# A change to a kernel

A Trainium2 kernel in raw Bass. Each change is traced through the code before it is run; then its result is given, and at the end why.

## The inputs

From the reference program:

~~~python
kernel_name = 'mk_adj_preln_d1_adj_256_ce24c2'
_drawn_inputs = setup_inputs
def setup_inputs(seed: int = 0):
    np.random.seed(seed)
    _w = jnp.asarray
    def _rec_inputs():
        import jax
        import jax.numpy as jnp
        _gk = jax.random.key(seed)
        x = -0.000929 + 1 * jax.random.normal(jax.random.fold_in(_gk, 1), (8192, 256), jnp.float32)
        _a = jax.random.bernoulli(jax.random.fold_in(_gk, 2), 0.000488281, (8192, 8192))
        adj = _a.astype(jnp.int32)
        return x, adj
    x, adj = _rec_inputs()
    def _L0_gnn_setup():
        import jax, jax.numpy as jnp
        import numpy as np
        N, IN_F, H, D = (4096, 256, 4, 64)
        NEG_SLOPE = 0.2
        key = jax.random.key(seed)
        ks = jax.random.split(key, 8)
        s_w = 1.0 / np.sqrt(H * D)
        s_u = 1.0
        return {'inputs': jax.random.normal(ks[0], (N, IN_F), jnp.float32), 'adj_mat': jax.random.randint(ks[1], (N, N), 0, 2, jnp.int32), 'weight': jax.random.normal(ks[2], (IN_F, H * D), jnp.float32) * s_w, 'weight_u': jax.random.normal(ks[3], (H, D, 1), jnp.float32) * s_u, 'weight_v': jax.random.normal(ks[4], (H, D, 1), jnp.float32) * s_u, 'bias': jax.random.normal(ks[5], (1, H * D), jnp.float32) * s_w, 'proj_w': jax.random.normal(ks[6], (H * D, IN_F), jnp.float32) * (1.0 / np.sqrt(IN_F)), 'proj_b': jax.random.normal(ks[7], (H * D,), jnp.float32) * (1.0 / np.sqrt(IN_F))}
    _L0_gnn_all = _L0_gnn_setup()
    _L0_gnn_in = {k: v for k, v in _L0_gnn_all.items() if k in ('weight', 'weight_u', 'weight_v', 'bias', 'proj_w', 'proj_b', )}
    del _L0_gnn_all
    return {
        "x": x,
        "adj": adj,
        "L0_gnn_weight": _L0_gnn_in["weight"],
        "L0_gnn_weight_u": _L0_gnn_in["weight_u"],
        "L0_gnn_weight_v": _L0_gnn_in["weight_v"],
        "L0_gnn_bias": _L0_gnn_in["bias"],
        "L0_gnn_proj_w": _L0_gnn_in["proj_w"],
        "L0_gnn_proj_b": _L0_gnn_in["proj_b"],
    }
def setup_inputs(seed=0):
    import zlib
    import numpy as np
    out = dict(_drawn_inputs(seed))
    spreads = {}
    factors = {}
    for name, (base, spread) in spreads.items():
        noise = np.random.default_rng([zlib.crc32(name.encode()), seed]).standard_normal(out[name].shape)
        drawn = base * np.exp(spread * noise) if base else spread * noise
        out[name] = jnp.asarray(drawn.astype(out[name].dtype))
    for name, factor in factors.items():
        out[name] = (out[name] * factor).astype(out[name].dtype)
    return out
~~~

## The kernel

This version passes the check below. Parts that the changes do not touch are left out, as marked.

~~~python
from contextlib import ExitStack
import concourse.bass as bass
from concourse import mybir
ALU = mybir.AluOpType
ACT = mybir.ActivationFunctionType
F32 = mybir.dt.float32
BF16 = mybir.dt.bfloat16
I32 = mybir.dt.int32
U32 = mybir.dt.uint32
AX_X = mybir.AxisListType.X
P = 128
SLOTS = 16
OWN = 5
SPILL = SLOTS - OWN
BLOCKS = OWN + 1
BITS = 8
LOAD = 4
UNITS = 4
HELD = 6
GS = 2
ALONE = 4
RING = 3
FIRST = 16
LAST = 16383
NEG = -1e30
SLOPE = 0.2
EPS = 1e-5
class Steps:
    def __init__(self, sem):
        self.sem, self.n = sem, 0
    def __call__(self, ins):
        ins.then_inc(self.sem, 1)
        self.n += 1
        return self.n
def gat_kernel(nc, x, adj, weight, weight_u, weight_v, bias, proj_wT, proj_b, out):
    N, D = x.shape
    H, HD = weight_u.shape[0], weight_u.shape[1]
    HF = H * HD
    KC = D // P
    TILES = N // P
    WORDS = N // BITS
    ROWS_STEP = P // BITS
    UT = BITS // UNITS
    BANKS = WORDS // 512
    CANDS = 64
    SEG = WORDS // (CANDS // 8)
    ROW = HF + H
    LOADS = TILES // LOAD
    assert 2 * N - 1 == LAST and LOADS == FIRST
    groups = [(t, GS) for t in range(0, TILES - ALONE, GS)] + [(t, 1) for t in range(TILES - ALONE, TILES)]
    G = len(groups)
    counts = [2, 1] * (G // 2 - 2) + [1] * (ALONE - 1)
    counts += [0] * (G + 2 - len(counts))
    assert sum(counts) == TILES - FIRST
    picks = [list(range(FIRST + sum(counts[:g]), FIRST + sum(counts[:g + 1]))) for g in range(G + 2)]
    for g in range(1, G):
        assert FIRST + sum(counts[:g]) >= groups[g][0] + groups[g][1]
    gathers = [sum(BLOCKS * groups[q][1] for q in range(g % RING, g + 1, RING)) for g in range(G)]
    R_OFF, R_ROW, R_F2, R_F1 = SLOTS, SLOTS + 1, SLOTS + 2, SLOTS + 2 + H
    REC = R_F1 + H
    SENT = R_F1 - OWN
    E_OFF, E_ROW, E_F2 = R_OFF - OWN, R_ROW - OWN, R_F2 - OWN
    with ExitStack() as ctx:
        def sb(name, shape, dt=F32):
            return ctx.enter_context(nc.sbuf_tensor(name, shape, dt))
        def ps(name, shape):
            return ctx.enter_context(nc.psum_tensor(name, shape, F32))
        def sem(name):
            return ctx.enter_context(nc.semaphore(name))
        table = nc.dram_tensor("support_table", (N, ROW), F32, kind="Internal").ap()
        adj_raw = sb("adj_raw", [P, HELD, UT, WORDS], I32)
        base = sb("base", [P, TILES, HF])
        record = sb("record", [P, TILES, REC])
        seg_top = sb("seg_top", [P, CANDS // 8])
        spilled = sb("spilled", [P, TILES], BF16)
        out_tile = sb("out_tile", [P, 4, HF])
        WIDE = RING * GS * BLOCKS * ROW
        att = sb("att", [P, WIDE])
        gathered = att[:, :].rearrange("p (r b k c) -> p r b k c", r=RING, b=GS, k=BLOCKS)
        XN = 2 * LOAD * D
        x_in = att[:, 0:XN].rearrange("p (b i d) -> p b i d", b=2, i=LOAD)
        xhat = att[:, XN:2 * XN].rearrange("p (b i d) -> p b i d", b=2, i=LOAD)
        SN = 2 * 2 * LOAD * ROW
        stage = att[:, 2 * XN:2 * XN + SN].rearrange("p (b h i c) -> p b h i c", b=2, h=2, i=LOAD)
        assert 2 * XN + SN <= WIDE
        uv_tmp = out_tile[:].rearrange("p (q c) d -> p q c d", q=2)
        ident = sb("ident", [P, P])
        ones_f = sb("ones_f", [P, 1])
        ones_b = sb("ones_b", [P, 1], BF16)
        before = sb("before", [P, P], BF16)
        minus_mid = sb("minus_mid", [P, P], BF16)
        w_all = sb("w_all", [P, KC, 2, ROW])
        uv_row = sb("uv_row", [P, 2, HF])
        bias_row = sb("bias_row", [P, HF])
        projb_row = sb("projb_row", [P, HF])
        eps_col = sb("eps_col", [P, 1])
        pack_w = sb("pack_w", [P, BITS, P], BF16)
        pack_i = sb("pack_i", [P, 1], I32)
        pack_blk = sb("pack_blk", [P, ROWS_STEP])
        ones_row = sb("ones_row", [2, P], BF16)
        place = sb("place", [2, WORDS], BF16)
        place_hi = sb("place_hi", [2, WORDS], BF16)
        bit_mask = sb("bit_mask", [P, BITS], I32)
        bit_code = sb("bit_code", [P, BITS], I32)
# ... lines 105 to 123 left out
        held = sb("held", [P, GS, SPILL])
        slot_pen = sb("slot_pen", [P, RING, GS, SPILL])
        mid = sb("mid", [P, GS])
        reach = sb("reach", [P, GS])
# ... lines 128 to 133 left out
        slot_nbr = sb("slot_nbr", [P, GS, SPILL])
        edge_nbr = sb("edge_nbr", [P, GS])
        idx = sb("idx", [P, RING, GS, BLOCKS], U32)
        score = sb("score", [P, GS, BLOCKS, H])
        void = sb("void", [P, GS, BLOCKS, H])
# ... lines 139 to 153 left out
        ps_words = [ps_words0, ps_two]
        ps_proj = [ps_agg, ps_two[:].rearrange("p (k e) -> p k e", k=2)]
        ps_t = [ps_list, ps_score]
        ps_row = ps_score[:, 0:GS * SPILL * H].rearrange("p (b k h) -> p b k h", b=GS, k=SPILL)
        ps_ref = ps_score[:, 256:256 + GS * H].rearrange("p (b h) -> p b h", b=GS)
        ps_rec = ps_list[:, 64:64 + GS * SENT].rearrange("p (b r) -> p b r", b=GS)
        def buffer_of(t):
            return 0 if t <= FIRST else (t - FIRST) % 2
        s_w_in = sem("weights_in")
        s_uv_mul = sem("weight_uv_products")
        s_uv = sem("weight_uv_ready")
        s_pool_const = sem("pool_constants")
        s_dve_const = sem("dve_constants")
        s_x_in = [sem(f"x_in{b}") for b in range(2)]
# ... lines 168 to 192 left out
        s_idx_spill = sem("spill_indices_ready")
        s_gather = [sem(f"rows_gathered{b}") for b in range(RING)]
        s_score = sem("slot_scores_ready")
        s_row = sem("row_scores_ready")
# ... lines 197 to 218 left out
        d_part = sem("dense_partial_product")
        d_acc = sem("dense_accumulated")
        d_tail = sem("dense_tail_chain")
        d_out = sem("dense_out_ready")
        d_stored = sem("dense_out_stored")
        adj_low = adj_raw[:].rearrange("p u s e -> p (u s e)").bitcast(mybir.dt.float8e4).rearrange(
            "p (u s e o) -> p u s e o", u=HELD, s=UT, o=4)[:, :, :, :, 0]
        dn_adj = adj_raw[:, 0:UNITS].rearrange("p u s e -> p (u s e)")
        dn_adjf = att[:, 0:P]
        dn_diag, dn_s, dn_zero, dn_e, dn_eT = (
            att[:, P + q * H * P:P + (q + 1) * H * P].rearrange("p (h m) -> p h m", h=H) for q in range(5))
        dn_rest = att[:, P + 5 * H * P:]
        dn_acc = dn_rest[:, 0:HF]
        dn_sup = dn_rest[:, HF:2 * HF]
        dn_max, dn_part, dn_ref, dn_den, dn_rden = (
            dn_rest[:, 2 * HF + q * H:2 * HF + (q + 1) * H] for q in range(5))
        dn_ones = dn_rest[:, 3 * HF:3 * HF + P]
        ps_f1 = ps_words0[:, 0:H * P].rearrange("p (h m) -> p h m", h=H)
        ps_eT = ps_words0[:, 512:512 + H * P].rearrange("p (h m) -> p h m", h=H)
        adj_v = adj.rearrange("(T u s n) (m e) -> T u (n m) s e", u=UNITS, s=UT, n=ROWS_STEP, m=BITS)
        x_v = x.rearrange("(g i p) d -> g p i d", i=LOAD, p=P)
        table_v = table.rearrange("(g i p) d -> g p i d", i=LOAD, p=P)
        out_v = out.rearrange("(t p) d -> t p d", p=P)
        adj_rows = adj.rearrange("(t p) m -> t p m", p=P)
        table_rows = table[:, 0:HF].rearrange("(t p) d -> t p d", p=P)
        POOL_CONSTS = 22
        W_LOADS = 2 * KC + 4
        block = ctx.enter_context(nc.Block())
        @block.sync
        def _(sp):
            def load_x(g):
                if g >= 2:
                    sp.wait_ge(s_xhat, LOAD * (g - 1))
                    sp.wait_ge(s_basev, LOAD * (g - 1))
                sp.dma_start(x_in[:, g % 2], x_v[g]).then_inc(s_x_in[g % 2], 16)
            def load_adj(t):
                for u in range(UNITS):
                    n = UNITS * t + u
                    if n >= HELD:
                        sp.wait_ge(s_adj_used, n - HELD + 1)
                    sp.dma_start(adj_raw[:, n % HELD], adj_v[t, u]).then_inc(s_adj_in[n % HELD], 16)
            load_x(0)
            for dst, src in ((uv_row[:, 0, :], weight_u.rearrange("h d o -> o (h d)")),
                             (uv_row[:, 1, :], weight_v.rearrange("h d o -> o (h d)")),
                             (bias_row[:, :], bias),
                             (projb_row[:, :], proj_b.rearrange("(o d) -> o d", o=1))):
                sp.dma_start(dst, src.to_broadcast([P, HF])).then_inc(s_w_in, 16)
            for c in range(KC):
                sp.dma_start(w_all[:, c, 0, 0:HF], proj_wT[c * P:(c + 1) * P, :]).then_inc(s_w_in, 16)
                sp.dma_start(w_all[:, c, 1, 0:HF], weight[c * P:(c + 1) * P, :]).then_inc(s_w_in, 16)
            load_adj(0)
            load_x(1)
# ... lines 271 to 279 left out
            with sp.If(sp.value_load(flag[0:1, 0:1], min_val=0, max_val=1) > 0):
                with sp.Fori(0, TILES) as i:
                    sp.wait_ge(d_init, i + 1)
                    sp.dma_start(dn_adj, adj_rows[i]).then_inc(d_adj_in, 16)
                    with sp.Fori(0, TILES) as c:
                        sp.wait_ge(d_acc, TILES * i + c + i + 1)
                        sp.dma_start(dn_sup, table_rows[c]).then_inc(d_sup_in, 16)
                    sp.wait_ge(d_out, i + 1)
                    sp.dma_start(out_v[i], out_tile[:, 0, :]).then_inc(d_stored, 16)
                sp.wait_ge(d_stored, 16 * TILES)
        @block.tensor
        def _(pe):
            def transposes(t):
                pe.wait_ge(s_xhat, t + 1)
                if t >= 2:
                    pe.wait_ge(s_hT, t - 1)
                for c in range(KC):
                    mm = nc.tensor.transpose(ps_t[t % 2][:, c * P:(c + 1) * P],
                                             xhat[:, t // LOAD % 2, t % LOAD, c * P:(c + 1) * P], ident[:])
                mm.then_inc(s_xT, 1)
            def project(t):
                pe.wait_ge(s_hT, t + 1)
                if t >= 2:
                    pe.wait_ge(s_staged, t - 1)
                for half in range(2):
                    for c in range(KC):
                        mm = nc.tensor.matmul(ps_proj[t % 2][:, half, 0:ROW], hT[:, t % 2, c * P:(c + 1) * P],
                                              w_all[:, c, half, :], start=(c == 0), stop=(c == KC - 1))
                mm.then_inc(s_proj, 1)
            def pack_places(t):
                if buffer_of(t) == 1 and t == FIRST + 1:
                    pe.wait_ge(s_staged, TILES)
                elif t > 0:
                    pe.wait_ge(s_words_seen, t if t <= FIRST else t - 1)
                for k in range(BANKS):
                    nc.tensor.matmul(ps_words[buffer_of(t)][:, k * 512:(k + 1) * 512], ones_row[:],
                                     place[:, k * 512:(k + 1) * 512], start=True, stop=False)
            def pack_unit(t, u):
                n = UNITS * t + u
                pe.wait_ge(s_adj_in[n % HELD], 16 * (n // HELD + 1))
                for s in range(UT):
                    for k in range(BANKS):
                        mm = nc.tensor.matmul(ps_words[buffer_of(t)][:, k * 512:(k + 1) * 512],
                                              pack_w[:, u * UT + s, :], adj_low[:, n % HELD, s, k * 512:(k + 1) * 512],
                                              start=False, stop=(u == UNITS - 1 and s == UT - 1))
                mm.then_inc(s_adj_used, 1)
            pe.wait_ge(s_pool_const, POOL_CONSTS)
            pe.wait_ge(s_dve_const, 10)
            pack_places(0)
# ... lines 329 to 342 left out
            def offsets(g):
                first, size = groups[g]
                pe.wait_ge(s_spilled, g + 1)
                if g > 0:
                    pe.wait_ge(s_rec_sb, g)
                nc.tensor.matmul(ps_list[:, 0:size], before[:], spilled[:, first:first + size], start=True, stop=True)
                nc.tensor.matmul(ps_list[:, GS:GS + size], minus_mid[:], spilled[:, first:first + size],
                                 start=True, stop=True).then_inc(s_offset, 1)
            def edge_records(g):
                first, size = groups[g]
                pe.wait_ge(s_onehot, g + 1)
                pe.wait_ge(s_filed, g + 1)
                for b in range(size):
                    mm = nc.tensor.matmul(ps_rec[:, b], onehot[:, g % 2, b], record[:, first + b, OWN:R_F1],
                                          start=True, stop=True)
                mm.then_inc(s_rec, 1)
            def row_scores(g):
                pe.wait_ge(s_score, g + 1)
                for b in range(groups[g][1]):
                    mm = nc.tensor.matmul(ps_row[:, b].rearrange("p k h -> p (k h)"), onehotT[:, g % 2, b],
                                          score_slot[:, b].rearrange("p k h -> p (k h)"), start=True, stop=True)
                mm.then_inc(s_row, 1)
            def edge_refs(g):
                pe.wait_ge(s_ref, g + 1)
                for b in range(groups[g][1]):
                    mm = nc.tensor.matmul(ps_ref[:, b], onehot[:, g % 2, b], row_ref[:, b], start=True, stop=True)
                mm.then_inc(s_refe, 1)
            def aggregate(g):
                first, size = groups[g]
                if g > 0:
                    pe.wait_ge(s_out, first)
                for b in range(size):
                    pe.wait_ge(s_weighted, first + b + 1)
                    for k in range(BLOCKS):
                        mm = nc.tensor.matmul(ps_agg[:, b, 0:ROW], ident[:] if k < OWN else onehotT[:, g % 2, b],
                                              gathered[:, g % RING, b, k], start=(k == 0), stop=(k == BLOCKS - 1))
                    mm.then_inc(s_agg, 1)
            pe.wait_ge(s_staged, TILES)
# ... lines 381 to 411 left out
                def spread_f1(n):
                    pe.wait_ge(d_diag, n + 1)
                    nc.tensor.matmul(ps_f1, dn_ones, dn_diag, start=True, stop=True).then_inc(d_f1, 1)
# ... lines 415 to 421 left out
                            mm = nc.tensor.transpose(ps_eT[:, h, :], dn_e[:, h, :], ident[:])
                        mm.then_inc(d_expT, 1)
                        pe.wait_ge(d_sup_in, 16 * (TILES * i + c + 1))
                        pe.wait_ge(d_expT_sb, TILES * i + c + 1)
                        for h in range(H):
                            mm = nc.tensor.matmul(ps_agg[:, 0, h * HD:(h + 1) * HD], dn_eT[:, h, :],
                                                  dn_sup[:, h * HD:(h + 1) * HD], start=True, stop=True)
                        mm.then_inc(d_part, 1)
        @block.scalar
        def _(act):
            step = Steps(s_act)
            def deviation(g):
                act.wait_ge(s_stats, g + 1)
                nc.scalar.activation(std[:], mean_var[:, :, 1], ACT.Sqrt, bias=eps_col[:, 0:1]).then_inc(s_std, 1)
            def transposed(t):
                act.wait_ge(s_xT, t + 1)
                if t >= 2:
                    act.wait_ge(s_proj, t - 1)
                nc.scalar.activation(hT[:, t % 2, :], ps_t[t % 2][:, 0:KC * P], ACT.Relu).then_inc(s_hT, 1)
            def staged(t):
                act.wait_ge(s_proj, t + 1)
                nc.scalar.activation(stage[:, t // LOAD % 2, :, t % LOAD, :], ps_proj[t % 2][:, :, 0:ROW],
                                     ACT.Copy).then_inc(s_staged, 1)
            act.wait_ge(s_dve_const, 10)
            deviation(0)
            for g in range(LOADS):
                for q in range(LOAD + 1):
                    if q < LOAD:
                        transposed(LOAD * g + q)
                    if q == 1 and g >= 2:
                        act.wait_ge(s_based, LOAD * (g - 1))
                        act.wait_ge(s_rows_out[g % 2], 16 * (g // 2))
                    if q > 0:
                        staged(LOAD * g + q - 1)
                    if q == 2 and g + 1 < LOADS:
                        deviation(g + 1)
                act.wait_ge(s_staged, LOAD * (g + 1))
                act.dma_start(table_v[g], stage[:, g % 2, 1]).then_inc(s_rows_out[g % 2], 16)
            def clear(g):
                size = groups[g][1]
                if g >= RING:
                    last, n = groups[g - RING]
                    act.wait_ge(s_agg, last + n)
                nc.scalar.activation(gathered[:, g % RING, 0:size, :, HF:],
                                     row_no[:, 0:size * BLOCKS * H].rearrange("p (b k h) -> p b k h", b=size, k=BLOCKS),
                                     ACT.Copy, scale=0.0, bias=NEG).then_inc(s_cleared, 1)
            def distances(g):
                first, size = groups[g]
                act.wait_ge(s_spilled, g + 1)
                if g > 0:
                    act.wait_ge(s_onehot, g)
                nc.scalar.activation(reach[:, 0:size], spilled[:, first:first + size], ACT.Square, scale=0.5)
                nc.scalar.activation(slot_pen[:, g % RING, 0:size], held[:, 0:size], ACT.Copy, scale=-NEG,
                                     bias=NEG).then_inc(s_slot_pen, 1)
                act.wait_ge(s_offset, g + 1)
                n = step(nc.scalar.activation(mid[:, 0:size], ps_list[:, GS:GS + size], ACT.Copy))
                nc.scalar.activation(record[:, first:first + size, R_OFF], ps_list[:, 0:size],
                                     ACT.Copy).then_inc(s_filed, 1)
                act.wait_ge(s_act, n)
                for b in range(size):
                    last = nc.scalar.activation(distance[:, b], edge_odd[:], ACT.Square, scale=0.5,
                                                bias=mid[:, b:b + 1])
                last.then_inc(s_distance, 1)
            def record_edges(g):
                size = groups[g][1]
                act.wait_ge(s_rec, g + 1)
                if g >= 2:
                    act.wait_ge(s_score, g - 1)
                nc.scalar.activation(edge_rec[:, g % 2, 0:size], ps_rec[:, 0:size], ACT.Copy).then_inc(s_rec_sb, 1)
            def exponential(g):
                size = groups[g][1]
                act.wait_ge(s_shifted, g + 1)
                for b in range(size):
                    last = nc.scalar.activation(gathered[:, g % RING, b, :, HF:], shifted[:, b], ACT.Exp)
                last.then_inc(s_exp, 1)
            def store_out(g):
                first, size = groups[g]
                for t in range(first, first + size):
                    act.wait_ge(s_out, t + 1)
                    act.dma_start(out_v[t], out_tile[:, t % 4, :]).then_inc(s_stored[t % 4], 16)
            for b in range(2):
                act.wait_ge(s_rows_out[b], 16 * (LOADS // 2))
            act.wait_ge(s_xhat, TILES)
            act.wait_ge(s_xT, TILES)
            act.wait_ge(s_based, TILES)
            for g in range(RING):
                clear(g)
            distances(0)
            for g in range(G + 2):
                if g < G:
                    record_edges(g)
                if RING <= g + 1 < G:
                    clear(g + 1)
                if 0 < g <= G:
# ... lines 516 to 518 left out
                if g + 1 < G:
                    distances(g + 1)
            act.wait_ge(s_flag, 1)
            with act.If(act.value_load(flag[0:1, 0:1], min_val=0, max_val=1) > 0):
                with act.Fori(0, TILES * TILES) as n:
                    act.wait_ge(d_shift, n + 1)
                    nc.scalar.activation(dn_e, dn_s, ACT.Exp).then_inc(d_exp, 1)
                    act.wait_ge(d_expT, n + 1)
                    nc.scalar.activation(dn_eT, ps_eT, ACT.Copy).then_inc(d_expT_sb, 1)
        @block.gpsimd
        def _(pool):
            ramp = dict(allow_small_or_imprecise_dtypes=True)
            const = Steps(s_pool_const)
            const(pool.memset(pack_blk[:], 1.0))
            const(pool.iota(pack_i[:], [[0, 1]], base=0, channel_multiplier=1))
            const(pool.iota(place[:], [[0, WORDS // 256], [1, 256]], base=0, channel_multiplier=0, **ramp))
            const(pool.iota(place_hi[:], [[256, WORDS // 256], [0, 256]], base=0, channel_multiplier=0, **ramp))
            pool.wait_ge(s_pool_const, const.n)
            const(pool.affine_select(pack_blk[:], pack_blk[:], [[-BITS, ROWS_STEP]], ALU.is_ge, 0.0, base=0,
                                     channel_multiplier=1))
            const(pool.affine_select(place[:], place[:], [[0, WORDS]], ALU.is_ge, 0.0, base=0, channel_multiplier=-1))
            const(pool.affine_select(place_hi[:], place_hi[:], [[0, WORDS]], ALU.is_ge, 0.0, base=-1,
                                     channel_multiplier=1))
            pool.wait_ge(s_pool_const, const.n)
            const(pool.affine_select(pack_blk[:], pack_blk[:], [[BITS, ROWS_STEP]], ALU.is_ge, 0.0, base=BITS - 1,
                                     channel_multiplier=-1))
            const(pool.tensor_tensor(place[:], place[:], place_hi[:], ALU.add))
            const(pool.memset(ident[:], 0.0))
            const(pool.memset(before[:], 1.0))
            const(pool.iota(bit_ramp[:], [[1, BITS]], base=WORDS.bit_length() - 1, channel_multiplier=0))
            const(pool.iota(bit_code[:], [[-WORDS, BITS]], base=LAST, channel_multiplier=0))
            pool.wait_ge(s_pool_const, const.n)
            const(pool.affine_select(ident[:], ident[:], [[-1, P]], ALU.not_equal, 1.0, base=0, channel_multiplier=1))
            const(pool.affine_select(before[:], before[:], [[1, P]], ALU.is_gt, 0.0, base=0, channel_multiplier=-1))
            const(pool.iota(edge_odd[:], [[2, P]], base=1, channel_multiplier=0, **ramp))
            const(pool.iota(edge_at[:], [[0, 1]], base=0, channel_multiplier=1, **ramp))
            const(pool.iota(slot_no[:], [[1, SPILL]], base=0, channel_multiplier=0, **ramp))
            const(pool.iota(row_no[:], [[1, P]], base=1, channel_multiplier=0, **ramp))
            const(pool.iota(record[:, :, R_ROW], [[0, TILES]], base=1, channel_multiplier=1, **ramp))
            const(pool.memset(att[:, 2 * XN + SN:], 0.0))
            pool.wait_ge(s_w_in, 16 * W_LOADS)
            const(pool.tensor_tensor(bias_row[:], bias_row[:], projb_row[:], ALU.add))
            assert const.n == POOL_CONSTS
            pool.wait_ge(s_pool_const, POOL_CONSTS)
            for t in range(TILES):
                g, q = t // LOAD, t % LOAD
                if q == 0:
                    pool.wait_ge(s_x_in[g % 2], 16 * (g // 2 + 1))
                pool.tensor_tensor(base[:, t], x_in[:, g % 2, q, :], bias_row[:], ALU.add).then_inc(s_basev, 1)
                pool.wait_ge(s_staged, t + 1)
                pool.tensor_copy(record[:, t, R_F2:].rearrange("p (a h) -> p a h", a=2), stage[:, g % 2, :, q, HF:])
                pool.wait_ge(s_basev, t + 1)
                pool.tensor_tensor(base[:, t], base[:, t], stage[:, g % 2, 0, q, 0:HF], ALU.add).then_inc(s_based, 1)
            for b in range(2):
                pool.wait_ge(s_rows_out[b], 16 * (LOADS // 2))
            def gather(g, b, k):
                pool.indirect_dma_start(gathered[:, g % RING, b, k, :], None, table,
                                        bass.IndirectOffsetOnAxis(idx[:, g % RING, b, k:k + 1], 0),
                                        bounds_check=N - 1, oob_is_err=False).then_inc(s_gather[g % RING], 16)
            def gather_own(g):
                pool.wait_ge(s_idx_own, g + 1)
                pool.wait_ge(s_cleared, g + 1)
                for b in range(groups[g][1]):
                    for k in range(OWN):
                        gather(g, b, k)
            def gather_spill(g):
                pool.wait_ge(s_idx_spill, g + 1)
                for b in range(groups[g][1]):
                    gather(g, b, OWN)
            for g in range(G):
                gather_own(g)
                gather_spill(g)
        @block.vector
        def _(dve):
            v = nc.vector
            step = Steps(s_dve)
            const = Steps(s_dve_const)
            def after(n):
                dve.wait_ge(s_dve, n)
            const(v.memset(eps_col[:], EPS))
# ... lines 599 to 603 left out
            const(v.memset(seg_top[:], 0.0))
            dve.wait_ge(s_pool_const, 14)
            dve.wait_ge(s_dve_const, 7)
            v.tensor_tensor(bit_mask[:], bit_one[:], bit_ramp[:], ALU.logical_shift_left)
# ... lines 608 to 613 left out
            for s in range(BITS):
                last = v.tensor_scalar(pack_w[:, s, s * ROWS_STEP:(s + 1) * ROWS_STEP], pack_blk[:],
                                       pack_i[:].bitcast(F32)[:, 0:1], None, ALU.mult)
            const(last)
            dve.wait_ge(s_pool_const, POOL_CONSTS)
            const(v.scalar_tensor_tensor(minus_mid[:], ident[:], -0.5, before[:], ALU.mult, ALU.subtract))
            dve.wait_ge(s_w_in, 16 * W_LOADS)
            for q in range(2):
                for c in range(KC):
                    v.tensor_tensor(uv_tmp[:, q, c], w_all[:, c, 1, 0:HF], uv_row[:, q, :],
                                    ALU.mult).then_inc(s_uv_mul, 1)
            dve.wait_ge(s_uv_mul, 2 * KC)
            for q in range(2):
                for c in range(KC):
                    v.tensor_reduce(w_all[:, c, 1 - q, HF:], uv_tmp[:, q, c].rearrange("p (h d) -> p h d", h=H), AX_X,
                                    ALU.add).then_inc(s_uv, 1)
            const(v.tensor_copy(missed[:, 3:4], ones_f[:]))
            assert const.n == 10
            def pick_words(t, at):
                ps = ps_words[buffer_of(t)]
                dve.wait_ge(s_adj_used, UNITS * (t + 1))
                for s in range(CANDS // 8):
                    last = v.max(cand[:, s * 8:(s + 1) * 8], ps[:, s * SEG:(s + 1) * SEG])
                last.then_inc(s_words_seen, 1)
                dve.wait_ge(s_words_seen, t + 1)
                v.tensor_tensor(seg_top[:], seg_top[:], cand[:, 7::8], ALU.max)
                after(step(v.max(words[:, at, 0:8], cand[:])))
                after(step(v.match_replace(cand_rest[:], words[:, at, 0:8], cand[:], 0.0)))
                return step(v.max(words[:, at, 8:16], cand_rest[:]))
            def split_words(first, size, n):
# ... lines 644 to 652 left out
                after(step(v.scalar_tensor_tensor(codes[:, 0:size].rearrange("p b e -> p (b e)"),
                                                  marks[:, 0:k].rearrange("p k b -> p (k b)"), 0.0,
                                                  codes_i[:, 0:k].rearrange("p k b -> p (k b)"), ALU.is_gt, ALU.mult)))
                for b in range(size):
                    t = first + b
                    after(step(v.max(record[:, t, 0:8], codes[:, b])))
                    after(step(v.match_replace(codes_rest[:], record[:, t, 0:8], codes[:, b], 0.0)))
                    n = step(v.max(record[:, t, 8:16], codes_rest[:]))
                return n
            for g in range(LOADS):
# ... lines 663 to 668 left out
                for q in range(LOAD):
                    last = v.bn_aggr(mean_var[:, q, :], stats[:, q, :])
                last.then_inc(s_stats, 1)
                dve.wait_ge(s_stats, g + 1)
                dve.wait_ge(s_std, g + 1)
                after(step(v.reciprocal(rstd[:], std[:])))
                if g >= 2:
                    dve.wait_ge(s_xT, LOAD * (g - 1))
                for q in range(LOAD):
                    v.tensor_scalar(xhat[:, g % 2, q, :], x_in[:, g % 2, q, :], mean_var[:, q, 0:1],
                                    rstd[:, q:q + 1], ALU.subtract, ALU.mult).then_inc(s_xhat, 1)
                picked = split_words(g, 1, pick_words(g, 0))
            def list_own(g):
                first, size = groups[g]
                after(picked)
                if g > 0:
                    dve.wait_ge(s_slot_pen, g)
                nbr = record[:, first:first + size, 0:SLOTS]
                n = step(v.tensor_single_scalar(held[:, 0:size], nbr[:, :, OWN:], 0.0, ALU.is_gt))
                if g >= RING:
                    dve.wait_ge(s_gather[g % RING], 16 * gathers[g - RING])
                v.tensor_scalar(idx[:, g % RING, 0:size, 0:OWN], nbr[:, :, 0:OWN], -1.0, float(LAST), ALU.mult,
                                ALU.add).then_inc(s_idx_own, 1)
                after(n)
                with nc.allow_low_precision(reason="counts up to 11 are exact"):
                    v.tensor_reduce(spilled[:, first:first + size], held[:, 0:size], AX_X,
                                    ALU.add).then_inc(s_spilled, 1)
            def one_hot(g):
                size = groups[g][1]
                dve.wait_ge(s_distance, g + 1)
                for b in range(size):
                    last = v.tensor_scalar(onehot[:, g % 2, b], distance[:, b], reach[:, b:b + 1], None, ALU.is_lt)
                last.then_inc(s_onehot, 1)
            def list_spill(g):
                size = groups[g][1]
                rec = edge_rec[:, g % 2, 0:size]
                hot = slot_hot[:, g % 2, 0:size]
                dve.wait_ge(s_rec_sb, g + 1)
                after(step(v.tensor_scalar(edge_slot[:, 0:size], rec[:, :, E_OFF], -1.0, edge_at[:, 0:1], ALU.mult,
                                           ALU.add)))
                after(step(v.tensor_tensor(hot, slot_no[:].unsqueeze(1).to_broadcast([P, size, SPILL]),
                                           edge_slot[:, 0:size].unsqueeze(2).to_broadcast([P, size, SPILL]),
                                           ALU.is_equal)))
                after(step(v.tensor_tensor(slot_nbr[:, 0:size], hot, rec[:, :, 0:SPILL], ALU.mult)))
                after(step(v.tensor_reduce(edge_nbr[:, 0:size], slot_nbr[:, 0:size], AX_X, ALU.add)))
                v.tensor_scalar(idx[:, g % RING, 0:size, OWN], edge_nbr[:, 0:size], -1.0, float(LAST), ALU.mult,
                                ALU.add).then_inc(s_idx_spill, 1)
                for b in range(size):
                    v.tensor_scalar(onehotT[:, g % 2, b], row_no[:], rec[:, b, E_ROW:E_ROW + 1], None, ALU.is_equal)
            def scores(g):
                first, size = groups[g]
                rows = gathered[:, g % RING, 0:size]
                sc, vd = score[:, 0:size], void[:, 0:size]
                dve.wait_ge(s_gather[g % RING], 16 * gathers[g])
                f2 = record[:, first:first + size, R_F2:R_F1]
                v.tensor_tensor(sc[:, :, 0:OWN], rows[:, :, 0:OWN, HF:],
                                f2.unsqueeze(2).to_broadcast([P, size, OWN, H]), ALU.add)
                after(step(v.tensor_tensor(sc[:, :, OWN], rows[:, :, OWN, HF:],
                                           edge_rec[:, g % 2, 0:size, E_F2:], ALU.add)))
                flat = sc.rearrange("p b k h -> p (b k h)")
                after(step(v.scalar_tensor_tensor(flat, flat, SLOPE, flat, ALU.mult, ALU.max)))
                vflat = vd.rearrange("p b k h -> p (b k h)")
                after(step(v.tensor_single_scalar(vflat, flat, 0.0, ALU.is_equal)))
                own = row_score[:, 0:size, 0:OWN].rearrange("p b k h -> p b (k h)")
                v.scalar_tensor_tensor(own, vd[:, :, 0:OWN].rearrange("p b k h -> p b (k h)"), NEG,
                                       sc[:, :, 0:OWN].rearrange("p b k h -> p b (k h)"), ALU.mult, ALU.add)
                after(step(v.scalar_tensor_tensor(sc[:, :, OWN], vd[:, :, OWN], NEG, sc[:, :, OWN], ALU.mult,
                                                  ALU.add)))
                v.tensor_tensor(score_slot[:, 0:size],
                                slot_hot[:, g % 2, 0:size].unsqueeze(3).to_broadcast([P, size, SPILL, H]),
                                sc[:, :, OWN].unsqueeze(2).to_broadcast([P, size, SPILL, H]),
                                ALU.mult).then_inc(s_score, 1)
            def row_maximum(g):
                size = groups[g][1]
                dve.wait_ge(s_row, g + 1)
                dve.wait_ge(s_slot_pen, g + 1)
                after(step(v.tensor_tensor(row_score[:, 0:size, OWN:], ps_row[:, 0:size],
                                           slot_pen[:, g % RING, 0:size].unsqueeze(3).to_broadcast(
                                               [P, size, SPILL, H]), ALU.add)))
                after(step(v.tensor_reduce(row_max[:, 0:size], row_score[:, 0:size].rearrange("p b k h -> p b h k"),
                                           AX_X, ALU.max)))
                flat = row_max[:, 0:size].rearrange("p b h -> p (b h)")
                v.scalar_tensor_tensor(row_ref[:, 0:size].rearrange("p b h -> p (b h)"), flat, 0.1 * NEG, flat,
                                       ALU.is_gt, ALU.mult).then_inc(s_ref, 1)
            def shift(g):
                size = groups[g][1]
                dve.wait_ge(s_ref, g + 1)
                if g > 0:
                    dve.wait_ge(s_exp, g)
                v.tensor_tensor(shifted[:, 0:size, 0:OWN], row_score[:, 0:size, 0:OWN],
                                row_ref[:, 0:size].unsqueeze(2).to_broadcast([P, size, OWN, H]), ALU.subtract)
                dve.wait_ge(s_refe, g + 1)
                v.tensor_tensor(shifted[:, 0:size, OWN], score[:, 0:size, OWN], ps_ref[:, 0:size],
                                ALU.subtract).then_inc(s_shifted, 1)
            def weigh(g):
                dve.wait_ge(s_exp, g + 1)
                for b in range(groups[g][1]):
                    rows = gathered[:, g % RING, b]
                    r = rows[:, :, 0:HF].rearrange("p k (h d) -> p k h d", h=H)
                    v.tensor_tensor(r, r, rows[:, :, HF:].unsqueeze(3).to_broadcast([P, BLOCKS, H, HD]),
                                    ALU.mult).then_inc(s_weighted, 1)
            def output(g):
                first, size = groups[g]
                dve.wait_ge(s_agg, first + size)
                after(step(v.tensor_single_scalar(denom[:, 0:size], ps_agg[:, 0:size, HF:ROW], 0.5, ALU.max)))
                after(step(v.reciprocal(rdenom[:, 0:size], denom[:, 0:size])))
                for b in range(size):
# ... lines 776 to 778 left out
                    for h in range(H):
                        cols = slice(h * HD, (h + 1) * HD)
                        last = v.scalar_tensor_tensor(out_tile[:, t % 4, cols], ps_agg[:, b, cols],
                                                      rdenom[:, b, h:h + 1], base[:, t, cols], ALU.mult, ALU.add)
                    last.then_inc(s_out, 1)
            dve.wait_ge(s_based, TILES)
            list_own(0)
            for g in range(G + 2):
# ... lines 787 to 809 left out
                if g == G - 1:
                    after(picked)
                    v.tensor_reduce(missed[:, 0:1], record[:, :, SLOTS - 1], AX_X, ALU.max)
                    after(step(v.tensor_reduce(missed[:, 1:2], seg_top[:], AX_X, ALU.max)))
                    after(step(v.tensor_single_scalar(missed[:, 1:2], missed[:, 1:2], float(WORDS), ALU.is_ge)))
# ... lines 815 to 821 left out
            with dve.If(dve.value_load(flag[0:1, 0:1], min_val=0, max_val=1) > 0):
                LINKS = [8, 8]
                def dense_scores(i, c, second, link):
                    n = 2 * TILES * i + TILES * second + c
                    v.tensor_copy(dn_adjf, dn_adj[:, bass.ds(c * P, P)])
                    v.tensor_tensor(dn_diag, ident[:].unsqueeze(1).to_broadcast([P, H, P]),
                                    record[:, bass.ds(c, 1), R_F1:].rearrange("p o h -> p h o").to_broadcast([P, H, P]),
                                    ALU.mult).then_inc(d_diag, 1)
                    dve.wait_ge(d_f1, n + 1)
                    link(v.tensor_tensor(dn_s, ps_f1, record[:, bass.ds(i, 1), R_F2:R_F1].rearrange(
# ... lines 832 to 836 left out
                def chain(at, second):
                    n = [0]
                    def link(ins):
                        n[0] += 1
                        ins.then_inc(d_chain[second], 1)
                        dve.wait_ge(d_chain[second], LINKS[second] * at + n[0])
                    return n, link
                with dve.Fori(0, TILES) as i:
# ... lines 845 to 877 left out
                    v.tensor_tensor(dn_acc.rearrange("p (h d) -> p h d", h=H), dn_acc.rearrange("p (h d) -> p h d", h=H),
                                    dn_rden.unsqueeze(2).to_broadcast([P, H, HD]), ALU.mult).then_inc(d_tail, 1)
                    dve.wait_ge(d_tail, 7 * i + 7)
                    v.tensor_tensor(out_tile[:, 0, :], dn_acc,
                                    base[:, bass.ds(i, 1), :].rearrange("p o d -> p (o d)"), ALU.add).then_inc(d_out, 1)
                    dve.wait_ge(d_stored, 16 * (i + 1))
def kernel(x, adj, L0_gnn_weight, L0_gnn_weight_u, L0_gnn_weight_v, L0_gnn_bias, L0_gnn_proj_w, L0_gnn_proj_b):
# ... lines 885 to 889 left out
    given = {"x": x, "adj": adj, "weight": L0_gnn_weight, "weight_u": L0_gnn_weight_u,
             "weight_v": L0_gnn_weight_v, "bias": L0_gnn_bias,
             "proj_wT": _np.asarray(L0_gnn_proj_w).T, "proj_b": L0_gnn_proj_b}
    arrays, args = {}, []
    for name, a in given.items():
        a = _np.ascontiguousarray(a)
        arrays[f"in_{name}"] = a
        args.append(nc.dram_tensor(f"in_{name}", a.shape, _mybir.dt.from_np(a.dtype), kind="ExternalInput").ap())
    out = nc.dram_tensor("out", tuple(x.shape), F32, kind="ExternalOutput").ap()
# ... lines 899 to 902 left out
~~~

## The check

Each version is built for the chip and then run in the instruction-level simulator with its race detector on. The run must end, and the outputs must be finite and agree with the reference within bounds. A version can fail by a data race, a semaphore race, a deadlock, NaN or inf, wrong values, a read of memory that it has not written, or a refusal by the build. The simulator fills memory that was never written with NaN and refuses most reads of bytes that still belong to an earlier tile.

## Change 1, to the kernel above

~~~diff
--- before.py
+++ after.py
@@ -45,6 +45,7 @@
     CANDS = 64
     SEG = WORDS // (CANDS // 8)
     ROW = HF + H
+    STRIDE = 272
     LOADS = TILES // LOAD
     assert 2 * N - 1 == LAST and LOADS == FIRST
     groups = [(t, GS) for t in range(0, TILES - ALONE, GS)] + [(t, 1) for t in range(TILES - ALONE, TILES)]
@@ -67,7 +68,7 @@
             return ctx.enter_context(nc.psum_tensor(name, shape, F32))
         def sem(name):
             return ctx.enter_context(nc.semaphore(name))
-        table = nc.dram_tensor("support_table", (N, ROW), F32, kind="Internal").ap()
+        table = nc.dram_tensor("support_table", (N, STRIDE), F32, kind="Internal").ap()[:, 0:ROW]
         adj_raw = sb("adj_raw", [P, HELD, UT, WORDS], I32)
         base = sb("base", [P, TILES, HF])
         record = sb("record", [P, TILES, REC])
~~~

### Trace

1. Hunk 1 adds the constant `STRIDE = 272` beside `ROW = HF + H`, which is 256 + 4 = 260. Hunk 2 makes the internal DRAM tensor `support_table` `(N, STRIDE)` and binds `table` to `.ap()[:, 0:ROW]`. It touches the row pitch in DRAM and every user of `table`: `table_v`, `table_rows` and the gathers. No semaphore, PSUM bank, SBUF tile or index tile is edited.

2. Shapes. `table` was [8192, 260] with steps [260, 1] and is now [8192, 260] with steps [272, 1], at offset 0. Row r starts at 1088·r bytes instead of 1040·r. The allocation grows from 8,519,680 to 8,912,896 bytes of DRAM, small against 24 GiB. SBUF use stays put, because `stage` and `gathered` still take `ROW`. The new name `STRIDE` is defined before `table` uses it.

3. Does the split in `table_v = table.rearrange("(g i p) d -> g p i d", i=LOAD, p=P)` survive a padded pitch? It splits dim 0 only, and dim 0 has one uniform step of 272. With i=4 and p=128 the steps are g 139264, i 34816, p 272, d 1. The last dim is not merged with a row dim, so nothing requires contiguous rows.

4. The writes are `act.dma_start(table_v[g], stage[:, g % 2, 1])`. For g=0 they cover rows 0..511, for g=7 rows 3584..4095, for g=15 rows 7680..8191. Each row receives columns 0..259 from a source of shape [128, 4, 260], so both sides have the same shape. The outer dim stays 128, giving 16 engines, and each partition needs four runs of 1040 bytes, far below 65,535 descriptors per engine. Columns 260..271 of every row are never written.

5. Are the writes still ordered before the reads? Pool runs `pool.wait_ge(s_rows_out[b], 16 * (LOADS // 2))` for b = 0 and 1, which is 128 on each. Eight stores of 16 go to each semaphore, so 128 is the full count. As the Trainium skill's DMA page states, the full increment means that the data has landed. That wait precedes the first `gather`.

6. The gather is `indirect_dma_start(gathered[..., k, :], None, table, IndirectOffsetOnAxis(idx..., 0), bounds_check=N - 1, oob_is_err=False)`. The destination is [128, 260]. An index on axis 0 should move one step of that axis, 272 elements: index 0 reads 0..259, index 1 reads 272..531, index 4096 starts at 1,114,112, and index 8191 reads 2,227,952..2,228,211 of 2,228,224 elements. All of these lie inside the tensor and on written columns.

7. Could the index be scaled by the view's width, 260, instead of its step? Index 1 would then read flat elements 260..519, of which 260..271 are unwritten padding. The simulator fills that padding with NaN. The printed lines hand over `table` with its steps but do not show how the builder forms the multiplier, and the Trainium skill does not say. This stays the open risk. A builder that demands a whole contiguous tensor would refuse instead; the offset of 0 is at least unchanged.

8. Bounds for empty slots. `idx` is value·(−1) + 16383, so an empty slot (value 0) gives 16383. `bounds_check=N - 1` is 8191 and counts rows, so the padding does not alter which indices are skipped. Skipped rows keep the `NEG` columns written by `clear(g)` and finite older contents, with `pool.wait_ge(s_cleared, g + 1)` before the gather.

9. Gather counts. `gathers[0]` is 6·2 = 12, so scores wait for 192. The DMAs number 10 own and 2 spill, each adding 16: 192. The middle and last groups keep the same formula, because the number of DMAs is not edited.

10. The dense path reads `table[:, 0:HF].rearrange("(t p) d -> t p d", p=P)`, a slice of the slice: steps t 34816, p 272, d 1. `sp.dma_start(dn_sup, table_rows[c])` reads columns 0..255, all written. Trip c=63 begins at row 8064. `dense_scores` is partly left out, but it takes no new operand.

11. Alignment: 1088 is a multiple of 4, so every fp32 row start is aligned. The last dim is contiguous in 1040-byte runs, above the 512-byte line-rate minimum.

12. Weighing. Stores, dense loads, bounds, counts and waits all hold. The riskiest new access is the indirect gather over a padded view; it holds if the axis-0 index uses the step carried by `table`, as `IndirectOffsetOnAxis(..., 0)` expresses. The rival outcome is NaN from columns 260..271, met at the first groups. The printed lines favour a pass, with sizeable doubt left on the index scaling.

Verdict before the run: it passes the check (chance of passing: 60 in 100).

### Result

The version was refused by the build.

~~~text
AssertionError: indirect_dma_start: the indexed AP [[272, 8192], [1, 260]] (in_ when in_offset is given, out when out_offset is given) must be contiguous. The chip reads each indexed row at base + index * (product of the sizes after the offset axis) and ignores the AP's strides. Index a contiguous view instead, for example flatten the tensor and multiply the indices by the real row stride.
  line 529, in gat_kernel: @block.gpsimd
  line 590, in _: gather_own(g)
  line 584, in gather_own: gather(g, b, k)
  line 576, in gather: pool.indirect_dma_start(gathered[:, g % RING, b, k, :], None, table,
~~~

## Trying a fix

Step 7 located this fault: the gather's multiplier is not the view's step. The message's indexed AP `[[272, 8192], [1, 260]]` is `table`, cut by `.ap()[:, 0:ROW]`; the sizes after axis 0 give 260, against a pitch of 272. The gather needs the whole padded rows as its indexed view.

~~~diff
--- before.py
+++ after.py
@@ -69,5 +69,6 @@
         def sem(name):
             return ctx.enter_context(nc.semaphore(name))
-        table = nc.dram_tensor("support_table", (N, STRIDE), F32, kind="Internal").ap()[:, 0:ROW]
+        table_full = nc.dram_tensor("support_table", (N, STRIDE), F32, kind="Internal").ap()
+        table = table_full[:, 0:ROW]
         adj_raw = sb("adj_raw", [P, HELD, UT, WORDS], I32)
         base = sb("base", [P, TILES, HF])
@@ -574,5 +575,5 @@
                 pool.wait_ge(s_rows_out[b], 16 * (LOADS // 2))
             def gather(g, b, k):
-                pool.indirect_dma_start(gathered[:, g % RING, b, k, :], None, table,
+                pool.indirect_dma_start(gathered[:, g % RING, b, k, :], None, table_full,
                                         bass.IndirectOffsetOnAxis(idx[:, g % RING, b, k:k + 1], 0),
                                         bounds_check=N - 1, oob_is_err=False).then_inc(s_gather[g % RING], 16)
~~~

The indexed view becomes [[272, 8192], [1, 272]], which is contiguous, and its multiplier 272 equals the row pitch. Indices, `bounds_check=N - 1` and the gather counts stay. Stores and dense loads keep the 260-column view. The new risk is the width: the destination takes 260 elements of a 272-element row. If the row length follows the source, the build refuses or the padding is read; if it follows the destination, only written columns are read. Chance of passing: 66 in 100.

The patched version passed the check.

The pass confirms that the padded table, indexed as whole 272-element rows, is accepted and gives right values with a 260-element destination; the patched version was not run on a chip. The patch cures the fault for the check: the multiplier now equals the row pitch. It adds no wait and gives up no part of the change. "The gather needs the whole padded rows" is too strong: the message itself offers a flattened tensor with multiplied indices.

## Why change 1 failed

The rule is the build message's: an indirect DMA takes each indexed row at base plus index times the product of the sizes after the offset axis, whatever steps the view carries. Before the change the `(N, ROW)` tensor was contiguous, so that product and the row step were the same number, and this protected the call in `gather`. The direct DMAs through `table_v` and `table_rows` have no such index.

On a chip. The build refuses this version, so no program exists and nothing reaches a chip.

The trace in hindsight. Step 6 went wrong. It took "one step of that axis, 272 elements" for the offset on axis 0 and computed its sample addresses from it, though nothing printed shows that an axis index uses the view's step. Step 7 then raised the right doubt and even named a refusal for a view that is not contiguous. Step 12 nevertheless took the wording `IndirectOffsetOnAxis(..., 0)` as support for the step.

The printed code did show that slicing to `0:ROW` under a pitch of `STRIDE` makes the two candidate multipliers differ where before they were equal. The rule that chooses between them is the message's. The row starts that step 6 listed are those that the patched version reads, because its indexed view is the full padded row; `idx` in whole rows and `bounds_check=N - 1` could therefore stay. The arithmetic in steps 4, 9 and 10 recounts correctly.

To carry over. When a change pads, slices or rearranges the indexed side of an indirect DMA, check that the indexed view is still contiguous; here that means comparing the row step with the product of the sizes after the offset axis. If the view is not contiguous, it is refused. Index a contiguous view whose product is the real pitch, such as the full padded rows, or a flattened view with the indices multiplied by that pitch, and leave the slice to the direct DMAs.
